# Two-layer graph network with edge-gated sum, degree-normalised aggregation and node normalisation

A Trainium2 kernel in raw Bass, and a series of changes to it. Each change is traced through the code, then its result is given.

The kernel first computes `h` for every node by matmul and Gelu and stores it in a DRAM table, while the first 30 edge tiles gather rows of `x` directly, turn them through `bank_a` into `x2T`, and get their `h` rows in `gath` from `product`. Each of two rounds walks the sorted edges in units of five tiles, the last one shorter: the gpsimd queue gathers rows, the vector engine builds `onehot` (and `msg` in the first round), and the tensor engine accumulates a group of three units into one of two `seg` banks. `schedule` interleaves with these units the `add` of each finished group into `sumT` and the phases of 13 node chunks, which apply the dense layers and normalisation. Engines are ordered by counting semaphores such as `s_seg`, `s_add` and `s_xrows_kept`. If a runtime flag shows that the sorted windows do not fit, a general path recomputes both rounds from the stored `h`.

## The inputs

The reference program's inputs, by name, type and shape:

~~~text
x: float32 [6250, 96]
src: int32 [106250]
dst: int32 [106250]
edge_attr_96: float32 [106250, 96]
L0_gnn_W_pre: float32 [96, 96]
L0_gnn_b_pre: float32 [96]
L0_gnn_W1: float32 [96, 96]
L0_gnn_b1: float32 [96]
L0_gnn_W2: float32 [96, 96]
L0_gnn_b2: float32 [96]
L1_gnn_W_lin: float32 [96, 96]
L1_gnn_b_lin: float32 [96]
L1_gnn_W_root: float32 [96, 96]
L1_gnn_b_root: float32 [96]
~~~

## The kernel

This version passes the check below.

~~~python
from contextlib import ExitStack
import concourse.bass as bass
from concourse import mybir
F32 = mybir.dt.float32
I32 = mybir.dt.int32
ALU = mybir.AluOpType
ACT = mybir.ActivationFunctionType
AX = mybir.AxisListType
P = 128
N_NODES, D = 6250, 96
N_EDGES = 106250
EPS = 1e-5
ROWS = 127
UT = 5
GU = 3
BODY_TILES = N_EDGES // ROWS
REM = N_EDGES - BODY_TILES * ROWS
UNITS = BODY_TILES // UT
TAILS = [ROWS] * (BODY_TILES - UNITS * UT) + [REM]
ALL_UNITS = UNITS + 1
COLS = BODY_TILES + 1
GROUPS = UNITS // GU + 1
GT = GU * UT
LAST_COL = (GROUPS - 1) * GT
WIN = 128
WINDOWS = -(-N_NODES // WIN)
GS, ES, MS = 8, 4, 6
EARLY = 6
EARLY_TILES = EARLY * UT
CT = 4
CN = CT * P
NT = -(-N_NODES // P)
NP = NT * P
CHUNKS = -(-NT // CT)
REST = N_NODES - (NT - 1) * P
BATCHES = -(-EARLY_TILES // CT)
XT_AT = (0, 1, 4, 8, CHUNKS)
SLACK = 700
PHASES = (10, 8)
LATER = 2
assert REM > 0 and NT == (CHUNKS - 1) * CT + 1 and UT * D <= 512 and EARLY <= GS
def needed(c):
    edges = -(-N_EDGES * CN * (c + 1) // N_NODES) + SLACK
    return min(-(-edges // (ROWS * GT)), GROUPS)
def group_of(u):
    return min(u // GU, GROUPS - 1)
def first_unit(g):
    return g * GU
def last_unit(g):
    return UNITS if g == GROUPS - 1 else g * GU + GU - 1
def sizes(u):
    return [ROWS] * UT if u < UNITS else TAILS
def schedule(phases):
    after = [[] for _ in range(ALL_UNITS)]
    rest = []
    added = [min(last_unit(g) + LATER, ALL_UNITS) for g in range(GROUPS)]
    for g in range(GROUPS):
        if added[g] < ALL_UNITS:
            after[added[g]].append(("add", g))
        else:
            rest.append(("add", g))
    for c in range(CHUNKS):
        start = added[needed(c) - 1]
        for p in range(phases):
            if start + p < ALL_UNITS and needed(c) < GROUPS - 1:
                after[start + p].append((p, c))
            elif c < CHUNKS - 2:
                rest.append((p, c))
    tail = [("add", GROUPS - 2)] * (("add", GROUPS - 2) in rest) + [x for x in rest if x[0] != "add"]
    two = [(p, CHUNKS - 2) for p in range(phases)]
    one = [(p, CHUNKS - 1) for p in range(phases)]
    last = [("add", GROUPS - 1)]
    tail += two[:2] + last if needed(CHUNKS - 2) < GROUPS else last + two[:2]
    for p in range(phases):
        tail += two[p + 2:p + 3] + one[p:p + 1]
    return after, tail
def build(nc, x, xT_in, src, dst, first, edge, edge_tail, W_pre, b_pre, W1, b1, W2, b2,
          WlinT, b_lin, WrootT, b_root, out):
    with ExitStack() as ctx:
        def sb(name, shape, dt=F32):
            return ctx.enter_context(nc.sbuf_tensor(name, shape, dt))
        def sem(name):
            return ctx.enter_context(nc.semaphore(name))
        def sems(name):
            return [sem(name + "_r0"), sem(name + "_r1")]
        table = [nc.dram_tensor("table_h", (NP, D), F32).ap(),
                 nc.dram_tensor("table_t", (NP, D), F32).ap()]
        xT = sb("xT", [D + 1, NP])
        sumT = sb("sumT", [D + 1, NP + WIN])
        x2 = sb("x2", [P, NT, D])
        root = sb("root", [P, NT, D])
        dinv = sb("dinv", [P, NT])
        srcs = sb("srcs", [P, COLS], I32)
        dsts = sb("dsts", [P, COLS], I32)
        base = sb("base", [P, GROUPS], I32)
        rel = sb("rel", [P, COLS])
        taken = sb("taken", [P, GROUPS])
        ident = sb("ident", [P, P])
        iota = sb("iota", [P, WIN])
        win_start = sb("win_start", [P, WINDOWS])
        w_pre = sb("w_pre", [D + 1, D])
        w1 = sb("w1", [D, D])
        b1c = sb("b1c", [D, 1])
        w2 = sb("w2", [D + 1, D])
        w_lin = sb("w_lin", [D + 1, D])
        w_root = sb("w_root", [D + 1, D])
        gath = sb("gath", [P, GS * UT, D])
        edg = sb("edg", [P, ES, UT, D])
        msg = sb("msg", [P, MS, UT, D + 1])
        onehot = sb("onehot", [P, MS, UT, WIN])
        colsT = sb("colsT", [D + 1, 2, CN])
        xc = sb("xc", [P, 2, CT, D])
        y1 = sb("y1", [D + 1, 2, CN])
        y2 = sb("y2", [P, 2, CT, D])
        z = sb("z", [P, 2, CT, D])
        x2c = sb("x2c", [P, 2, CT, D])
        x2T = sb("x2T", [D + 1, 2, CN])
        ship = sb("ship", [P, 2, CT, D])
        bns = sb("bns", [P, 2, CT, 6])
        mean = sb("mean", [P, 2, CT])
        gap = sb("gap", [P, 2, CT])
        gap_sq = sb("gap_sq", [P, 2, CT])
        spread = sb("spread", [P, 2, 2, CT])
        inv = sb("inv", [P, 2, 2, CT])
        slot_idx = sb("slot_idx", [P, UT], I32)
        dst_f = sb("dst_f", [P, UT])
        extent = sb("extent", [P, 6])
        worst = sb("worst", [1, 1])
        flag = sb("flag", [1, 1], I32)
        def bank(name, shape):
            return ctx.enter_context(nc.psum_tensor(name, shape, F32))
        segs = bank("segs", [P, 2, 512])
        bank_a, bank_b, bank_c = (bank(f"bank_{q}", [P, 512]) for q in "abc")
        bank_d = bank("bank_d", [P, 512])
        edg_ps = bank("edg_ps", [P, 2, 512])
        seg = segs[:, :, 0:WIN]
        area_a = (bank_a, segs[:, 0, WIN:2 * WIN])
        area_b = (bank_b, segs[:, 1, WIN:WIN + P])
        area_c = (bank_c, bank_d[:, 0:P])
        iota_ps = bank_d[:, 512 - WIN:512]
        s_pad = sem("s_pad")
        s_ones = sem("s_ones")
        s_init = sem("s_init")
        s_identz = sem("s_identz")
        s_const = sem("s_const")
        s_zero = sem("s_zero")
        s_xT = [sem(f"s_xT{q}") for q in range(4)]
        s_wpre = sem("s_wpre")
        s_src_early = sem("s_src_early")
        s_src = sem("s_src")
        s_dst = sem("s_dst")
        s_w = sem("s_w")
        s_rel = sem("s_rel")
        s_ext = sem("s_ext")
        s_extT = sem("s_extT")
        s_flag = sem("s_flag")
        s_hmm = sem("s_hmm")
        s_h = sem("s_h")
        s_tab = sems("s_tab")
        s_xrows = [sem(f"s_xrows{b}") for b in range(BATCHES)]
        s_xrows_turned = sem("s_xrows_turned")
        s_xrows_kept = sem("s_xrows_kept")
        s_gath = [[sem(f"s_gath{r}_{s}") for s in range(GS)] for r in range(2)]
        s_edge = [sem(f"s_edge{s}") for s in range(ES)]
        s_edge_ps = sem("s_edge_ps")
        s_msg = sem("s_msg")
        s_oh = sems("s_oh")
        s_seg = sems("s_seg")
        s_add = sems("s_add")
        s_cleared = sems("s_cleared")
        s_go = sem("s_go")
        s_lidx = sems("s_lidx")
        s_lgath = sems("s_lgath")
        s_ledge = sem("s_ledge")
        s_lmsg = sem("s_lmsg")
        s_ldst = sems("s_ldst")
        s_lrel = sems("s_lrel")
        s_loh = sems("s_loh")
        s_lseg = sems("s_lseg")
        s_ladd = sems("s_ladd")
        s_xc = [sem(f"s_xc{s}") for s in range(2)]
        s_x1 = sem("s_x1")
        s_y1mm = sem("s_y1mm")
        s_x1n = sem("s_x1n")
        s_y1 = sem("s_y1")
        s_y2mm = sem("s_y2mm")
        s_y2 = sem("s_y2")
        s_zx = sem("s_zx")
        s_z = sem("s_z")
        s_x2 = sem("s_x2")
        s_x2t = sem("s_x2t")
        s_x2T = sem("s_x2T")
        s_tmm = sem("s_tmm")
        s_rmm = sem("s_rmm")
        s_root = sem("s_root")
        s_t = sem("s_t")
        s_agg = sem("s_agg")
        s_aggn = sem("s_aggn")
        s_f1 = sem("s_f1")
        s_f2 = sem("s_f2")
        s_f3 = sem("s_f3")
        s_y = sem("s_y")
        s_out = [sem(f"s_out{s}") for s in range(2)]
        s_stat = sems("s_stat")
        s_mean = sems("s_mean")
        s_var = sems("s_var")
        s_sqrt = sems("s_sqrt")
        s_inv = sems("s_inv")
        s_shipped = [sem(f"s_shipped{s}") for s in range(2)]
        plans = [schedule(n) for n in PHASES]
        def go_round(r, unit, add, step):
            after, rest = plans[r]
            def follow(items):
                for what, i in items:
                    if what == "add":
                        add(i)
                    else:
                        step(what, i, i, i % 2, 1 if i == CHUNKS - 1 else CT)
            for u in range(ALL_UNITS):
                unit(u)
                follow(after[u])
            follow(rest)
        def again(r, step):
            for c in range(CHUNKS):
                n = CHUNKS + c
                for p in range(PHASES[r]):
                    step(p, n, c, n % 2, 1 if c == CHUNKS - 1 else CT)
        def nodes_of(c, tiles=CT):
            return slice(c * CN, c * CN + tiles * P)
        def tiles_of(c, tiles=CT):
            return slice(c * CT, c * CT + tiles)
        def flat(a):
            return a.rearrange("p t d -> p (t d)")
        def rows_of(tab, c, tiles):
            return tab[c * CN:c * CN + tiles * P, :].rearrange("(t p) d -> p t d", p=P)
        def by_tile(bank, tiles, d=D):
            return bank[:, 0:tiles * d].rearrange("p (t d) -> p t d", d=d)
        def per_node(v, tiles):
            return v.unsqueeze(2).to_broadcast([P, tiles, D])
        def gathers_before(r, u):
            from_unit = EARLY if r == 0 else 0
            return sum(16 * len(sizes(v)) for v in range(from_unit, u + 1) if v % GS == u % GS)
        def edges_landed(u):
            return sum(16 * (1 if v < UNITS else len(TAILS)) for v in range(u + 1) if v % ES == u % ES)
        def batch(b):
            return range(b * CT, min((b + 1) * CT, EARLY_TILES))
        def slot_tiles(u):
            s = u % GS
            return slice(s * UT, s * UT + len(sizes(u)))
        def left_flag(eng):
            eng.wait_ge(s_flag, 1)
            reg = eng.alloc_register("left_flag")
            eng.reg_load(reg, flag[0:1, 0:1])
            return reg
        block = ctx.enter_context(nc.Block())
        @block.sync
        def _(sp):
            sp.dma_start(w_pre[0:D, :], W_pre).then_inc(s_wpre, 16)
            for q in range(4):
                cols = slice(XT_AT[q] * CN, min(XT_AT[q + 1] * CN, N_NODES))
                sp.dma_start(xT[0:D, cols], xT_in[:, cols]).then_inc(s_xT[q], 16)
            sp.wait_ge(s_pad, 1)
            sp.dma_start(dsts[0:ROWS, 0:COLS - 1], dst[0]).then_inc(s_dst, 16)
            sp.dma_start(base[:], first.partition_broadcast(P)).then_inc(s_dst, 16)
            sp.dma_start(dsts[0:REM, COLS - 1:COLS], dst[1]).then_inc(s_dst, 16)
            sp.dma_start(srcs[0:ROWS, EARLY_TILES:COLS - 1], src[0][:, EARLY_TILES:]).then_inc(s_src, 16)
            sp.dma_start(srcs[0:REM, COLS - 1:COLS], src[1]).then_inc(s_src, 16)
            def store_h(c, tiles):
                sp.wait_ge(s_h, c + 1)
                sp.dma_start(rows_of(table[0], c, tiles), root[:, tiles_of(c, tiles), :]
                             ).then_inc(s_tab[0], 16)
            def load_edges(u):
                s = u % ES
                if u < UNITS:
                    sp.dma_start(edg[0:ROWS, s].rearrange("p j d -> p (j d)"),
                                 edge[u * ROWS:(u + 1) * ROWS, :]).then_inc(s_edge[s], 16)
                else:
                    for j, k in enumerate(TAILS):
                        sp.dma_start(edg[0:k, s, j, :], edge_tail[j * ROWS:j * ROWS + k, :]
                                     ).then_inc(s_edge[s], 16)
            for c in range(CHUNKS):
                store_h(c, CT if c < CHUNKS - 1 else 1)
            for u in range(ES):
                load_edges(u)
            for dst_tile, src_ap in ((w1[:], W1), (b1c[:], b1),
                                     (w2[0:D, :], W2), (w2[D:D + 1, :], b2),
                                     (w_lin[0:D, :], WlinT), (w_lin[D:D + 1, :], b_lin),
                                     (w_root[0:D, :], WrootT), (w_root[D:D + 1, :], b_root)):
                sp.dma_start(dst_tile, src_ap).then_inc(s_w, 16)
            def unit_0(u):
                if u + ES < ALL_UNITS:
                    sp.wait_ge(s_edge_ps, u + 1)
                    load_edges(u + ES)
            def step_0(p, n, c, s, tiles):
                if p == 0:
                    if n >= 2:
                        sp.wait_ge(s_zx, n - 1)
                    if tiles == CT:
                        sp.dma_start(xc[:, s], rows_of(x, c, CT)).then_inc(s_xc[s], 16)
                    else:
                        sp.dma_start(xc[0:REST, s, 0, :], x[N_NODES - REST:N_NODES, :]
                                     ).then_inc(s_xc[s], 16)
                if p == 9:
                    sp.wait_ge(s_t, n + 1)
                    sp.dma_start(rows_of(table[1], c, tiles), ship[:, s, 0:tiles, :]
                                 ).then_inc(s_shipped[s], 16)
            def step_1(p, n, c, s, tiles):
                if p == 7:
                    sp.wait_ge(s_y, n + 1)
                    if tiles == CT:
                        sp.dma_start(rows_of(out, c, CT), ship[:, s]).then_inc(s_out[s], 16)
                    else:
                        sp.dma_start(out[N_NODES - REST:N_NODES, :], ship[0:REST, s, 0, :]
                                     ).then_inc(s_out[s], 16)
            def nothing(i):
                pass
            flag_reg = left_flag(sp)
            go_round(0, unit_0, nothing, step_0)
            go_round(1, nothing, nothing, step_1)
            with sp.If_ne(flag_reg, 0):
                with sp.Fori(0, UNITS) as g:
                    sp.wait_ge(s_lmsg, g + 1)
                    sp.dma_start(edg[0:ROWS, 0].rearrange("p j d -> p (j d)"),
                                 edge[bass.ds(g * ROWS, ROWS), :]).then_inc(s_ledge, 16)
                sp.wait_ge(s_lmsg, UNITS + 1)
                for j, k in enumerate(TAILS):
                    sp.dma_start(edg[0:k, 0, j, :], edge_tail[j * ROWS:j * ROWS + k, :]
                                 ).then_inc(s_ledge, 16)
                again(0, step_0)
                again(1, step_1)
                for s in range(2):
                    sp.wait_ge(s_out[s], 16 * CHUNKS)
            sp.wait_ge(s_out[0], 16 * (CHUNKS // 2 + 1))
            sp.wait_ge(s_out[1], 16 * (CHUNKS // 2))
        @block.gpsimd
        def _(pool):
            pool.iota(iota[:], [[1, WIN]], base=0, channel_multiplier=0,
                      allow_small_or_imprecise_dtypes=True)
            pool.memset(ident[:], 0.0).then_inc(s_identz, 1)
            pool.wait_ge(s_identz, 1)
            pool.affine_select(out=ident[:], in_=ident[:], compare_op=ALU.not_equal, fill=1.0, base=0,
                               pattern=[[-1, P]], channel_multiplier=1).then_inc(s_const, 1)
            pool.wait_ge(s_src_early, 16)
            for t in range(EARLY_TILES):
                pool.indirect_dma_start(
                    gath[0:ROWS, t, :], None, x,
                    bass.IndirectOffsetOnAxis(ap=srcs[0:ROWS, t:t + 1], axis=0)
                ).then_inc(s_xrows[t // CT], 16)
            pool.iota(win_start[:], [[WIN, WINDOWS]], base=0, channel_multiplier=0,
                      allow_small_or_imprecise_dtypes=True).then_inc(s_const, 1)
            pool.wait_ge(s_src, 16 * 2)
            pool.wait_ge(s_tab[0], 16 * CHUNKS)
            def gather(r, u):
                if r == 0:
                    if u >= GS:
                        pool.wait_ge(s_msg, u - GS + 1)
                elif u >= GS:
                    pool.wait_ge(s_seg[1], group_of(u - GS) + 1)
                for j, k in enumerate(sizes(u)):
                    t = u * UT + j
                    pool.indirect_dma_start(
                        gath[0:k, u % GS * UT + j, :], None, table[r],
                        bass.IndirectOffsetOnAxis(ap=srcs[0:k, t:t + 1], axis=0)
                    ).then_inc(s_gath[r][u % GS], 16)
            for u in range(EARLY, ALL_UNITS):
                gather(0, u)
            pool.wait_ge(s_msg, ALL_UNITS)
            for s in range(2):
                pool.wait_ge(s_shipped[s], 16 * len(range(s, CHUNKS, 2)))
            for u in range(ALL_UNITS):
                gather(1, u)
            flag_reg = left_flag(pool)
            with pool.If_ne(flag_reg, 0):
                for r in range(2):
                    if r == 1:
                        for s in range(2):
                            pool.wait_ge(s_shipped[s], 16 * CHUNKS)
                    with pool.Fori(0, UNITS) as g:
                        pool.wait_ge(s_lidx[r], g + 1)
                        pool.sem_inc(s_go, 1)
                        for j in range(UT):
                            pool.indirect_dma_start(
                                gath[0:ROWS, j, :], None, table[r],
                                bass.IndirectOffsetOnAxis(ap=slot_idx[0:ROWS, j:j + 1], axis=0)
                            ).then_inc(s_lgath[r], 16)
                    pool.wait_ge(s_lidx[r], UNITS + 1)
                    for j, k in enumerate(TAILS):
                        pool.indirect_dma_start(
                            gath[0:k, j, :], None, table[r],
                            bass.IndirectOffsetOnAxis(ap=slot_idx[0:k, j:j + 1], axis=0)
                        ).then_inc(s_lgath[r], 16)
        @block.scalar
        def _(act):
            act.dma_start(srcs[0:ROWS, 0:EARLY_TILES], src[0][:, 0:EARLY_TILES]).then_inc(s_src_early, 16)
            act.dma_start(w_pre[D:D + 1, :], b_pre).then_inc(s_wpre, 16)
            for c in range(CHUNKS):
                tiles = CT if c < CHUNKS - 1 else 1
                act.wait_ge(s_hmm, c + 1)
                act.activation(flat(root[:, tiles_of(c, tiles), :]), (bank_b, bank_c)[c % 2][:, 0:tiles * D],
                               ACT.Gelu).then_inc(s_h, 1)
            act.wait_ge(s_init, 1)
            for b in range(BATCHES + 1):
                if b < BATCHES:
                    act.wait_ge(s_xrows_turned, b + 1)
                    cols = slice(0, len(batch(b)) * P)
                    act.copy(x2T[0:D, b % 2, cols].rearrange("d (t p) -> d t p", p=P)[:, :, 0:ROWS],
                             bank_a[0:D, cols].rearrange("d (t p) -> d t p", p=P)[:, :, 0:ROWS]
                             ).then_inc(s_xrows_kept, 1)
                if b > 0:
                    c = CHUNKS + b - 1
                    act.wait_ge(s_hmm, c + 1)
                    tiles = batch(b - 1)
                    act.activation(flat(gath[:, tiles.start:tiles.stop, :]),
                                   (bank_b, bank_c)[c % 2][:, 0:len(tiles) * D], ACT.Gelu
                                   ).then_inc(s_h, 1)
            def unit_0(u):
                s = u % ES
                act.wait_ge(s_edge[s], edges_landed(u))
                if u >= 2:
                    act.wait_ge(s_msg, u - 1)
                if u < UNITS:
                    act.copy(edg_ps[0:ROWS, u % 2, 0:UT * D], edg[0:ROWS, s].rearrange("p j d -> p (j d)")
                             ).then_inc(s_edge_ps, 1)
                else:
                    for j, k in enumerate(TAILS):
                        last = act.copy(edg_ps[0:k, u % 2, j * D:(j + 1) * D], edg[0:k, s, j, :])
                    last.then_inc(s_edge_ps, 1)
            def step_0(p, n, c, s, tiles):
                if p == 2:
                    act.wait_ge(s_y1mm, n + 1)
                    act.activation(y1[0:D, s, 0:tiles * P], area_a[tiles == 1][0:D, 0:tiles * P], ACT.Gelu,
                                   bias=b1c[:, 0:1]).then_inc(s_y1, 1)
                if p == 4:
                    act.wait_ge(s_y2mm, n + 1)
                    act.activation(flat(y2[:, s, 0:tiles]), area_b[tiles == 1][:, 0:tiles * D], ACT.Gelu
                                   ).then_inc(s_y2, 1)
                    act.wait_ge(s_var[0], n + 1)
                    act.activation(spread[:, s, :, 0:tiles], spread[:, s, :, 0:tiles], ACT.Sqrt
                                   ).then_inc(s_sqrt[0], 1)
                if p == 7:
                    act.wait_ge(s_x2t, n + 1)
                    act.copy(x2T[0:D, s, 0:tiles * P], area_a[tiles == 1][0:D, 0:tiles * P]).then_inc(s_x2T, 1)
                if p == 9:
                    act.copy(flat(x2[:, tiles_of(c, tiles), :]), flat(x2c[:, s, 0:tiles]))
                    act.wait_ge(s_rmm, n + 1)
                    act.copy(flat(root[:, tiles_of(c, tiles), :]), area_c[tiles == 1][:, 0:tiles * D]
                             ).then_inc(s_root, 1)
            def step_1(p, n, c, s, tiles):
                if p == 4:
                    act.wait_ge(s_var[1], n + 1)
                    act.activation(spread[:, s, 0, 0:tiles], spread[:, s, 0, 0:tiles], ACT.Sqrt
                                   ).then_inc(s_sqrt[1], 1)
            def nothing(i):
                pass
            flag_reg = left_flag(act)
            act.wait_ge(s_w, 8 * 16)
            act.wait_ge(s_tab[0], 16 * CHUNKS)
            go_round(0, unit_0, nothing, step_0)
            go_round(1, nothing, nothing, step_1)
            with act.If_ne(flag_reg, 0):
                for r in range(2):
                    with act.Fori(0, UNITS) as g:
                        act.wait_ge(s_ladd[r], g * WINDOWS + 1)
                        act.copy(slot_idx[0:ROWS, :], srcs[0:ROWS, bass.ds(g * UT, UT)]
                                 ).then_inc(s_lidx[r], 1)
                    act.wait_ge(s_ladd[r], UNITS * WINDOWS + 1)
                    act.copy(slot_idx[0:ROWS, 0:len(TAILS)], srcs[0:ROWS, UNITS * UT:COLS]
                             ).then_inc(s_lidx[r], 1)
                    again(r, (step_0, step_1)[r])
        def general_dve(dve, r, rows):
            dve.memset(sumT[:], 0.0).then_inc(s_cleared[r], 1)
            dve.wait_ge(s_cleared[r], 1)
            if r == 0:
                dve.wait_ge(s_const, 2)
                dve.sem_inc(s_lmsg, 1)
            dve.sem_inc(s_ladd[r], 1)
            def general_unit(g, ks):
                k, tiles = ROWS, len(ks)
                dve.wait_ge(s_ladd[r], g * WINDOWS + 1)
                dve.tensor_copy(dst_f[0:k, 0:tiles], dsts[0:k, bass.ds(g * UT, tiles)]).then_inc(s_ldst[r], 1)
                if r == 0:
                    dve.wait_ge(s_lgath[0], g * (16 * UT) + 16 * tiles)
                    dve.wait_ge(s_ledge, g * 16 + 16 * (tiles if ks is TAILS else 1))
                    if ks is TAILS:
                        for j, rows_j in enumerate(ks):
                            last = dve.tensor_tensor(msg[0:rows_j, 0, j, 0:D], gath[0:rows_j, j, :],
                                                     edg[0:rows_j, 0, j, :], ALU.mult)
                        last.then_inc(s_lmsg, 1)
                    else:
                        dve.tensor_tensor(msg[0:k, 0, 0:tiles, 0:D], gath[0:k, 0:tiles],
                                          edg[0:k, 0, 0:tiles], ALU.mult).then_inc(s_lmsg, 1)
                with dve.Fori(0, WINDOWS) as w:
                    dve.wait_ge(s_ldst[r], g + 1)
                    dve.wait_ge(s_ladd[r], g * WINDOWS + w + 1)
                    dve.tensor_scalar(rel[0:k, 0:tiles], dst_f[0:k, 0:tiles],
                                      win_start[0:k, bass.ds(w, 1)], None, ALU.subtract
                                      ).then_inc(s_lrel[r], 1)
                    dve.wait_ge(s_lrel[r], g * WINDOWS + w + 1)
                    dve.tensor_tensor(
                        onehot[0:k, 0, 0:tiles],
                        iota_ps[0:k].unsqueeze(1).to_broadcast([k, tiles, WIN]),
                        rel[0:k, 0:tiles].unsqueeze(2).to_broadcast([k, tiles, WIN]),
                        ALU.is_equal).then_inc(s_loh[r], 1)
                    dve.wait_ge(s_lseg[r], g * WINDOWS + w + 1)
                    dve.tensor_tensor(sumT[0:rows, bass.ds(w * WIN, WIN)],
                                      sumT[0:rows, bass.ds(w * WIN, WIN)],
                                      seg[0:rows, 0, :], ALU.add).then_inc(s_ladd[r], 1)
            with dve.Fori(0, UNITS) as g:
                general_unit(g, sizes(0))
            general_unit(UNITS, TAILS)
            dve.wait_ge(s_ladd[r], ALL_UNITS * WINDOWS + 1)
        def mean_and_var(dve, r, n, s, tiles, ready):
            dve.wait_ge(ready, n + 1)
            for t in range(tiles):
                last = dve.bn_stats(bns[:, s, t, :], z[:, s, t, :])
            last.then_inc(s_stat[r], 1)
            dve.wait_ge(s_stat[r], n + 1)
            even, dev_even, odd, dev_odd = (bns[:, s, 0:tiles, q] for q in (1, 2, 4, 5))
            m, g, q, v = mean[:, s, 0:tiles], gap[:, s, 0:tiles], gap_sq[:, s, 0:tiles], \
                spread[:, s, 0, 0:tiles]
            dve.tensor_tensor(m, even, odd, ALU.add)
            dve.tensor_tensor(g, even, odd, ALU.subtract)
            dve.tensor_tensor(v, dev_even, dev_odd, ALU.add).then_inc(s_mean[r], 1)
            dve.wait_ge(s_mean[r], n * 2 + 1)
            dve.tensor_scalar(m, m, 0.5, None, ALU.mult)
            dve.scalar_tensor_tensor(out=q, in0=g, scalar=0.25, in1=g, op0=ALU.mult, op1=ALU.mult)
            dve.tensor_scalar(v, v, 1.0 / D, EPS, ALU.mult, ALU.add).then_inc(s_mean[r], 1)
            dve.wait_ge(s_mean[r], n * 2 + 2)
            dve.tensor_tensor(v, v, q, ALU.add).then_inc(s_var[r], 1)
        def normalise(dve, s, tiles, to):
            for t in range(tiles):
                last = dve.tensor_scalar(to[:, s, t, :], z[:, s, t, :], mean[:, s, t:t + 1],
                                         inv[:, s, 0, t:t + 1], ALU.subtract, ALU.mult)
            return last
        def node_stage_0(dve, p, n, c, s, tiles):
            if p == 0:
                if n < CHUNKS:
                    dve.wait_ge(s_add[0], needed(c))
                if n >= 2:
                    dve.wait_ge(s_x1n, n - 1)
                dve.tensor_tensor(colsT[:, s, 0:tiles * P], sumT[:, nodes_of(c, tiles)],
                                  xT[:, nodes_of(c, tiles)], ALU.add).then_inc(s_x1, 1)
                dve.wait_ge(s_x1, n + 1)
                dve.memset(sumT[:, nodes_of(c, tiles)], 0.0).then_inc(s_zero, 1)
            if p == 3:
                dve.wait_ge(s_x1n, n + 1)
                dve.wait_ge(s_xc[s], n // 2 * 16 + 16)
                turned = by_tile(area_c[tiles == 1], tiles, D + 1)
                dve.tensor_scalar(spread[:, s, 1, 0:tiles], turned[:, :, D], -1.0, 1.0,
                                  ALU.add, ALU.max)
                dve.tensor_tensor(z[:, s, 0:tiles], xc[:, s, 0:tiles], turned[:, :, 0:D], ALU.add
                                  ).then_inc(s_zx, 1)
            if p == 4:
                dve.wait_ge(s_zx, n + 1)
                dve.wait_ge(s_y2, n + 1)
                dve.tensor_tensor(z[:, s, 0:tiles], z[:, s, 0:tiles], y2[:, s, 0:tiles], ALU.add
                                  ).then_inc(s_z, 1)
                mean_and_var(dve, 0, n, s, tiles, s_z)
            if p == 5:
                dve.wait_ge(s_sqrt[0], n + 1)
                dve.reciprocal(inv[:, s, :, 0:tiles], spread[:, s, :, 0:tiles]).then_inc(s_inv[0], 1)
                dve.wait_ge(s_inv[0], n + 1)
                if n >= 2:
                    dve.wait_ge(s_root, n - 1)
                normalise(dve, s, tiles, x2c).then_inc(s_x2, 1)
                dve.tensor_copy(dinv[:, tiles_of(c, tiles)], inv[:, s, 1, 0:tiles])
            if p == 9:
                dve.wait_ge(s_tmm, n + 1)
                if n >= 2:
                    dve.wait_ge(s_shipped[s], n // 2 * 16)
                dve.tensor_tensor(ship[:, s, 0:tiles], by_tile(area_b[tiles == 1], tiles),
                                  per_node(inv[:, s, 1, 0:tiles], tiles), ALU.mult).then_inc(s_t, 1)
        def node_stage_1(dve, p, n, c, s, tiles):
            if p == 0:
                if n < CHUNKS:
                    dve.wait_ge(s_add[1], needed(c))
                if n >= 2:
                    dve.wait_ge(s_aggn, n - 1)
                dve.tensor_copy(colsT[0:D, s, 0:tiles * P], sumT[0:D, nodes_of(c, tiles)]
                                ).then_inc(s_agg, 1)
            if p == 2:
                dve.wait_ge(s_aggn, n + 1)
                dve.tensor_tensor(z[:, s, 0:tiles], by_tile(area_b[tiles == 1], tiles),
                                  per_node(dinv[:, tiles_of(c, tiles)], tiles), ALU.mult
                                  ).then_inc(s_f1, 1)
                dve.wait_ge(s_f1, n + 1)
                dve.tensor_tensor(z[:, s, 0:tiles], z[:, s, 0:tiles], root[:, tiles_of(c, tiles), :],
                                  ALU.add).then_inc(s_f2, 1)
                dve.wait_ge(s_f2, n + 1)
                dve.scalar_tensor_tensor(out=flat(z[:, s, 0:tiles]), in0=flat(z[:, s, 0:tiles]),
                                         scalar=0.0, in1=flat(x2[:, tiles_of(c, tiles), :]),
                                         op0=ALU.max, op1=ALU.add).then_inc(s_f3, 1)
                mean_and_var(dve, 1, n, s, tiles, s_f3)
            if p == 5:
                dve.wait_ge(s_sqrt[1], n + 1)
                dve.reciprocal(inv[:, s, 0, 0:tiles], spread[:, s, 0, 0:tiles]).then_inc(s_inv[1], 1)
                if n == 0:
                    for q in range(2):
                        dve.wait_ge(s_shipped[q], 16 * len(range(q, CHUNKS, 2)))
                if n >= 2:
                    dve.wait_ge(s_out[s], n // 2 * 16)
                dve.wait_ge(s_inv[1], n + 1)
                normalise(dve, s, tiles, ship).then_inc(s_y, 1)
        @block.vector
        def _(dve):
            dve.memset(srcs[:, COLS - 1:COLS], 0)
            dve.memset(dsts[:, COLS - 1:COLS], N_NODES - 1)
            dve.memset(xT[:, N_NODES:NP], 0.0).then_inc(s_pad, 1)
            dve.wait_ge(s_pad, 1)
            for q in range(4):
                dve.memset(xT[D:D + 1, XT_AT[q] * CN:min(XT_AT[q + 1] * CN, NP)], 1.0).then_inc(s_ones, 1)
            dve.wait_ge(s_const, 1)
            dve.tensor_copy(iota_ps, iota[:])
            dve.memset(msg[:, :, :, D:D + 1], 1.0)
            dve.memset(y1[D:D + 1, :, :], 1.0)
            dve.memset(x2T[:], 1.0).then_inc(s_init, 1)
            taken_at = [0] + [needed(c) for c in range(CHUNKS)]
            for c in range(CHUNKS):
                if taken_at[c + 1] > taken_at[c]:
                    dve.memset(taken[:, taken_at[c]:taken_at[c + 1]], float(CN * c))
            dve.memset(sumT[:], 0.0).then_inc(s_zero, 1)
            dve.wait_ge(s_dst, 3 * 16)
            dve.memset(rel[:], 0.0).then_inc(s_rel, 1)
            dve.wait_ge(s_rel, 1)
            dve.tensor_tensor(
                rel[0:ROWS, 0:LAST_COL].rearrange("p (g j) -> p g j", j=GT),
                dsts[0:ROWS, 0:LAST_COL].rearrange("p (g j) -> p g j", j=GT),
                base[0:ROWS, 0:GROUPS - 1].unsqueeze(2).to_broadcast([ROWS, GROUPS - 1, GT]),
                ALU.subtract)
            dve.tensor_tensor(
                rel[0:ROWS, LAST_COL:COLS - 1], dsts[0:ROWS, LAST_COL:COLS - 1],
                base[0:ROWS, GROUPS - 1:GROUPS].to_broadcast([ROWS, COLS - 1 - LAST_COL]), ALU.subtract)
            dve.tensor_tensor(rel[0:REM, COLS - 1:COLS], dsts[0:REM, COLS - 1:COLS],
                              base[0:REM, GROUPS - 1:GROUPS], ALU.subtract)
            dve.tensor_tensor(taken[:], taken[:], base[:], ALU.subtract).then_inc(s_rel, 1)
            dve.wait_ge(s_rel, 2)
            dve.tensor_reduce(extent[:, 0:1], rel[:], AX.X, ALU.max)
            dve.tensor_reduce(extent[:, 1:2], rel[:], AX.X, ALU.min)
            dve.tensor_reduce(extent[:, 5:6], taken[:], AX.X, ALU.max).then_inc(s_ext, 1)
            dve.wait_ge(s_ext, 1)
            dve.tensor_scalar(extent[:, 3:4], extent[:, 0:1], -float(WIN - 1), None, ALU.add)
            dve.tensor_scalar(extent[:, 4:5], extent[:, 1:2], -1.0, None, ALU.mult).then_inc(s_ext, 1)
            dve.wait_ge(s_extT, 1)
            dve.tensor_reduce(worst[:], bank_a[0:1, 0:3 * P], AX.X, ALU.max).then_inc(s_ext, 1)
            dve.wait_ge(s_ext, 3)
            dve.tensor_scalar(flag[:], worst[:], 0.0, None, ALU.is_gt).then_inc(s_flag, 1)
            flag_reg = left_flag(dve)
            dve.wait_ge(s_zero, 1)
            dve.wait_ge(s_init, 1)
            for r in range(2):
                rows = (D + 1, D)[r]
                def unit(u, r=r):
                    s = u % MS
                    if u >= MS:
                        dve.wait_ge(s_seg[r], group_of(u - MS) + 1)
                    if u < UNITS:
                        dve.tensor_tensor(
                            onehot[0:ROWS, s], iota_ps[0:ROWS].unsqueeze(1).to_broadcast([ROWS, UT, WIN]),
                            rel[0:ROWS, u * UT:(u + 1) * UT].unsqueeze(2).to_broadcast([ROWS, UT, WIN]),
                            ALU.is_equal).then_inc(s_oh[r], 1)
                    else:
                        for j, k in enumerate(TAILS):
                            t = u * UT + j
                            last = dve.tensor_tensor(onehot[0:k, s, j, :], iota_ps[0:k, :],
                                                     rel[0:k, t:t + 1].to_broadcast([k, WIN]), ALU.is_equal)
                        last.then_inc(s_oh[r], 1)
                    if r == 1:
                        return
                    dve.wait_ge(s_edge_ps, u + 1)
                    if u < EARLY:
                        dve.wait_ge(s_h, CHUNKS - (-(u + 1) * UT // CT))
                    else:
                        dve.wait_ge(s_gath[0][u % GS], gathers_before(0, u))
                    if u < UNITS:
                        dve.tensor_tensor(
                            msg[0:ROWS, s, :, 0:D], gath[0:ROWS, slot_tiles(u), :],
                            edg_ps[0:ROWS, u % 2, 0:UT * D].rearrange("p (j d) -> p j d", d=D),
                            ALU.mult).then_inc(s_msg, 1)
                    else:
                        for j, k in enumerate(TAILS):
                            last = dve.tensor_tensor(msg[0:k, s, j, 0:D], gath[0:k, u % GS * UT + j, :],
                                                     edg_ps[0:k, u % 2, j * D:(j + 1) * D], ALU.mult)
                        last.then_inc(s_msg, 1)
                def add(g, r=r, rows=rows):
                    b = dve.value_load(base[0:1, g:g + 1], min_val=0, max_val=N_NODES - 1)
                    dve.wait_ge(s_seg[r], g + 1)
                    if g > 0:
                        dve.wait_ge(s_add[r], g)
                    dve.tensor_tensor(sumT[0:rows, bass.ds(b, WIN)], sumT[0:rows, bass.ds(b, WIN)],
                                      seg[0:rows, g % 2, :], ALU.add).then_inc(s_add[r], 1)
                def step(p, n, c, s, tiles, r=r):
                    (node_stage_0, node_stage_1)[r](dve, p, n, c, s, tiles)
                if r == 1:
                    dve.wait_ge(s_root, CHUNKS)
                    dve.wait_ge(s_zero, CHUNKS + 1)
                go_round(r, unit, add, step)
            with dve.If_ne(flag_reg, 0):
                for r in range(2):
                    def step_again(p, n, c, s, tiles, r=r):
                        (node_stage_0, node_stage_1)[r](dve, p, n, c, s, tiles)
                    general_dve(dve, r, (D + 1, D)[r])
                    again(r, step_again)
                    if r == 0:
                        dve.wait_ge(s_root, 2 * CHUNKS)
                        dve.wait_ge(s_zero, 2 * CHUNKS + 1)
        @block.tensor
        def _(pe):
            pe.wait_ge(s_wpre, 32)
            def product(bank, left_T, w, tiles):
                for t in range(tiles):
                    last = pe.matmul(bank[:, t * D:(t + 1) * D], left_T[:, t * P:(t + 1) * P], w[:],
                                     start=True, stop=True)
                return last
            for c in range(CHUNKS):
                tiles = CT if c < CHUNKS - 1 else 1
                if c in XT_AT:
                    pe.wait_ge(s_xT[XT_AT.index(c)], 16)
                    pe.wait_ge(s_ones, XT_AT.index(c) + 1)
                if c >= 2:
                    pe.wait_ge(s_h, c - 1)
                product((bank_b, bank_c)[c % 2], xT[:, c * CN:c * CN + tiles * P], w_pre, tiles
                        ).then_inc(s_hmm, 1)
            pe.wait_ge(s_const, 1)
            for b in range(BATCHES + 1):
                if b < BATCHES:
                    pe.wait_ge(s_xrows[b], 16 * len(batch(b)))
                    if b > 0:
                        pe.wait_ge(s_xrows_kept, b)
                    for t, tile in enumerate(batch(b)):
                        last = pe.transpose(bank_a[0:D, t * P:t * P + ROWS], gath[0:ROWS, tile, :],
                                            ident[0:ROWS, 0:ROWS])
                    last.then_inc(s_xrows_turned, 1)
                if b > 0:
                    c = CHUNKS + b - 1
                    pe.wait_ge(s_h, c - 1)
                    pe.wait_ge(s_xrows_kept, b)
                    product((bank_b, bank_c)[c % 2], x2T[:, (b - 1) % 2], w_pre, len(batch(b - 1))
                            ).then_inc(s_hmm, 1)
            pe.wait_ge(s_ext, 2)
            for q in range(3):
                last = pe.transpose(bank_a[0:1, q * P:(q + 1) * P], extent[:, 3 + q:4 + q], ident[:])
            last.then_inc(s_extT, 1)
            flag_reg = left_flag(pe)
            pe.wait_ge(s_w, 8 * 16)
            pe.wait_ge(s_init, 1)
            def freed(sem, n, tiles):
                before = n if tiles == CT else n - 1
                if before > 0:
                    pe.wait_ge(sem, before)
            def step_0(p, n, c, s, tiles):
                if p == 1:
                    pe.wait_ge(s_x1, n + 1)
                    freed(s_x2T, n, tiles)
                    pe.matmul(area_a[tiles == 1][0:D, 0:tiles * P], w1[:], colsT[0:D, s, 0:tiles * P],
                              start=True, stop=True).then_inc(s_y1mm, 1)
                    freed(s_root, n, tiles)
                    for t in range(tiles):
                        last = pe.transpose(area_c[tiles == 1][:, t * (D + 1):(t + 1) * (D + 1)],
                                            colsT[:, s, t * P:(t + 1) * P], ident[0:D + 1, 0:D + 1])
                    last.then_inc(s_x1n, 1)
                if p == 3:
                    pe.wait_ge(s_y1, n + 1)
                    freed(s_t, n, tiles)
                    product(area_b[tiles == 1], y1[:, s], w2, tiles).then_inc(s_y2mm, 1)
                if p == 6:
                    pe.wait_ge(s_x2, n + 1)
                    for t in range(tiles):
                        last = pe.transpose(area_a[tiles == 1][0:D, t * P:(t + 1) * P], x2c[:, s, t, :], ident[:])
                    last.then_inc(s_x2t, 1)
                if p == 8:
                    pe.wait_ge(s_x2T, n + 1)
                    product(area_b[tiles == 1], x2T[:, s], w_lin, tiles).then_inc(s_tmm, 1)
                    product(area_c[tiles == 1], x2T[:, s], w_root, tiles).then_inc(s_rmm, 1)
            def step_1(p, n, c, s, tiles):
                if p == 1:
                    pe.wait_ge(s_agg, n + 1)
                    freed(s_f1, n, tiles)
                    for t in range(tiles):
                        last = pe.transpose(area_b[tiles == 1][:, t * D:(t + 1) * D],
                                            colsT[0:D, s, t * P:(t + 1) * P], ident[0:D, 0:D])
                    last.then_inc(s_aggn, 1)
            def nothing(i):
                pass
            for r in range(2):
                rows = (D + 1, D)[r]
                def unit(u, r=r, rows=rows):
                    g = group_of(u)
                    pe.wait_ge(s_oh[r], u + 1)
                    if r == 0:
                        pe.wait_ge(s_msg, u + 1)
                    else:
                        pe.wait_ge(s_gath[1][u % GS], gathers_before(1, u))
                    if u == first_unit(g) and g >= 2:
                        pe.wait_ge(s_add[r], g - 1)
                    n = len(sizes(u))
                    for j, k in enumerate(sizes(u)):
                        values = msg[0:k, u % MS, j, 0:rows] if r == 0 else gath[0:k, u % GS * UT + j, 0:rows]
                        last = pe.matmul(seg[0:rows, g % 2, :], values, onehot[0:k, u % MS, j, :],
                                         start=(u == first_unit(g) and j == 0),
                                         stop=(u == last_unit(g) and j == n - 1))
                    if u == last_unit(g):
                        last.then_inc(s_seg[r], 1)
                go_round(r, unit, nothing, (step_0, step_1)[r])
            with pe.If_ne(flag_reg, 0):
                for r in range(2):
                    rows = (D + 1, D)[r]
                    def general_unit(g, ks, r=r, rows=rows):
                        tiles = len(ks)
                        with pe.Fori(0, WINDOWS) as w:
                            if r == 0:
                                pe.wait_ge(s_lmsg, g + 2)
                            else:
                                pe.wait_ge(s_lgath[1], g * (16 * UT) + 16 * tiles)
                            pe.wait_ge(s_loh[r], g * WINDOWS + w + 1)
                            pe.wait_ge(s_ladd[r], g * WINDOWS + w + 1)
                            for j, k in enumerate(ks):
                                values = msg[0:k, 0, j, 0:rows] if r == 0 else gath[0:k, j, 0:rows]
                                last = pe.matmul(seg[0:rows, 0, :], values, onehot[0:k, 0, j, :],
                                                 start=(j == 0), stop=(j == tiles - 1))
                            last.then_inc(s_lseg[r], 1)
                    with pe.Fori(0, UNITS) as g:
                        general_unit(g, sizes(0))
                    general_unit(UNITS, TAILS)
                    again(r, (step_0, step_1)[r])
def kernel(**inputs):
    import numpy as np
    import concourse.bacc as bacc
    from concourse.bass_utils import run_bass_kernel_spmd
    a = {k: np.asarray(v) for k, v in inputs.items()}
    def edge_columns(e):
        body = e[:BODY_TILES * ROWS].reshape(BODY_TILES, ROWS).T
        return body, e[BODY_TILES * ROWS:].reshape(REM, 1)
    src_body, src_tail = edge_columns(a["src"])
    dst_body, dst_tail = edge_columns(a["dst"])
    edge_body = a["edge_attr_96"][:UNITS * UT * ROWS].reshape(UNITS, UT, ROWS, D).transpose(0, 2, 1, 3)
    arrays = {
        "x": a["x"], "xT": a["x"].T,
        "src_body": src_body, "src_tail": src_tail, "dst_body": dst_body, "dst_tail": dst_tail,
        "first": a["dst"][::GT * ROWS][:GROUPS],
        "edge": edge_body.reshape(UNITS * ROWS, UT * D), "edge_tail": a["edge_attr_96"][UNITS * UT * ROWS:],
        "W_pre": a["L0_gnn_W_pre"], "b_pre": a["L0_gnn_b_pre"].reshape(1, D),
        "W1": a["L0_gnn_W1"], "b1": a["L0_gnn_b1"].reshape(D, 1),
        "W2": a["L0_gnn_W2"], "b2": a["L0_gnn_b2"].reshape(1, D),
        "WlinT": a["L1_gnn_W_lin"].T, "b_lin": a["L1_gnn_b_lin"].reshape(1, D),
        "WrootT": a["L1_gnn_W_root"].T, "b_root": a["L1_gnn_b_root"].reshape(1, D),
    }
    arrays = {k: np.ascontiguousarray(v) for k, v in arrays.items()}
    nc = bacc.Bacc("TRN2", target_bir_lowering=False, num_devices=1)
    d = {k: nc.dram_tensor(f"in_{k}", v.shape, mybir.dt.from_np(v.dtype), kind="ExternalInput").ap()
         for k, v in arrays.items()}
    out = nc.dram_tensor("out_y", (N_NODES, D), F32, kind="ExternalOutput").ap()
    build(nc, d["x"], d["xT"], (d["src_body"], d["src_tail"]), (d["dst_body"], d["dst_tail"]),
          d["first"], d["edge"], d["edge_tail"], d["W_pre"], d["b_pre"], d["W1"], d["b1"], d["W2"], d["b2"],
          d["WlinT"], d["b_lin"], d["WrootT"], d["b_root"], out)
    r = run_bass_kernel_spmd(nc, [{f"in_{k}": v for k, v in arrays.items()}], core_ids=[0])
    return r.results[0]["out_y"]
~~~

## The check

Each version is built for the chip and then run in the instruction-level simulator with its race detector on. The run must end, and the outputs must be finite and agree with the reference within bounds. A version can fail by a data race (a PSUM bank conflict among them), a semaphore race, a deadlock, NaN or inf, wrong values, a read of memory that it has not written, or a refusal by the build. The simulator fills memory that was never written with NaN and refuses most reads of bytes that still belong to an earlier tile.

## Change 1, to the kernel above

~~~diff
--- before.py
+++ after.py
@@ -613,7 +613,7 @@
             dve.tensor_copy(iota_ps, iota[:])
             dve.memset(msg[:, :, :, D:D + 1], 1.0)
             dve.memset(y1[D:D + 1, :, :], 1.0)
-            dve.memset(x2T[:], 1.0).then_inc(s_init, 1)
+            dve.memset(x2T[D:D + 1, :, :], 1.0).then_inc(s_init, 1)
             taken_at = [0] + [needed(c) for c in range(CHUNKS)]
             for c in range(CHUNKS):
                 if taken_at[c + 1] > taken_at[c]:
~~~

The change narrows the initial memset of `x2T` from the whole buffer to its row `D`, leaving `ROWS` at 127. Two things are to be checked: whether every column of `x2T` that `product` reads in the early batches has been written by then, and whether row `D` of `x2T` holds ones, ordered by `s_init`, before the first matmul that reads it.

The early copy on the scalar engine takes `[:, :, 0:ROWS]` of every `P`-wide tile. With `ROWS = 127` that writes columns 0 to 126 of rows 0 to 95, and the new memset writes row 96 alone. The only other writer of `x2T`, the `p == 7` copy, stands later in the scalar engine's stream. After `pe.wait_ge(s_xrows_kept, b)` with `b` at 1, `product` takes `x2T[:, (b - 1) % 2]`, and its first matmul reads `left_T[:, t * P:(t + 1) * P]`: 97 rows by 128 columns. Rows 0 to 95 of column 127 were never written, so this read breaks the check.

Row 96 is filled across both slots and the memset increments `s_init`. `act.wait_ge(s_init, 1)` precedes the copy whose `s_xrows_kept` the tensor engine awaits, so that place holds.

The Trainium skill ("TensorE: Matmul & The Clock Gate") gives the product as `lhsT.T @ rhs`. In `gath`, column 127 therefore reaches only partition 127, which `gath[0:ROWS, slot_tiles(u), :]` leaves out. A chip's output would not be harmed; the simulator's rule is broken.

Verdict: it reads memory that it has not written, or goes out of bounds.

Result: the version read memory that it had not written, or went out of bounds.

~~~text
RuntimeError: Attempt to read data for sbuf tensor x2T (id: 35) accessed memory that's partially uninitialized
~~~

## Change 2, to the kernel above

~~~diff
--- before.py
+++ after.py
@@ -10,7 +10,7 @@
 N_NODES, D = 6250, 96
 N_EDGES = 106250
 EPS = 1e-5
-ROWS = 127
+ROWS = 128
 UT = 5
 GU = 3
 BODY_TILES = N_EDGES // ROWS
@@ -403,9 +403,7 @@
                 if b < BATCHES:
                     act.wait_ge(s_xrows_turned, b + 1)
                     cols = slice(0, len(batch(b)) * P)
-                    act.copy(x2T[0:D, b % 2, cols].rearrange("d (t p) -> d t p", p=P)[:, :, 0:ROWS],
-                             bank_a[0:D, cols].rearrange("d (t p) -> d t p", p=P)[:, :, 0:ROWS]
-                             ).then_inc(s_xrows_kept, 1)
+                    act.copy(x2T[0:D, b % 2, cols], bank_a[0:D, cols]).then_inc(s_xrows_kept, 1)
                 if b > 0:
                     c = CHUNKS + b - 1
                     act.wait_ge(s_hmm, c + 1)
@@ -613,7 +611,7 @@
             dve.tensor_copy(iota_ps, iota[:])
             dve.memset(msg[:, :, :, D:D + 1], 1.0)
             dve.memset(y1[D:D + 1, :, :], 1.0)
-            dve.memset(x2T[:], 1.0).then_inc(s_init, 1)
+            dve.memset(x2T[D:D + 1, :, :], 1.0).then_inc(s_init, 1)
             taken_at = [0] + [needed(c) for c in range(CHUNKS)]
             for c in range(CHUNKS):
                 if taken_at[c + 1] > taken_at[c]:
~~~

The change raises `ROWS` from 127 to 128, copies whole column ranges from `bank_a` to `x2T`, and sets only row `D` of `x2T` to one. Two things are to be checked: whether the transposes into `bank_a` write every column the copy and `product` then read, and whether the recomputed `needed` and `schedule` place each `add` before the `s_add` wait that counts it.

Each early transpose writes `bank_a[0:D, t * P:t * P + ROWS]`, now 128 columns, so adjacent tiles leave no gap. The copy takes `cols = slice(0, len(batch(b)) * P)`: 512 columns for seven batches, 256 for the last, which holds tiles 28 and 29. `s_xrows_turned` orders the copy after the transposes, and `s_xrows_kept` orders `product` after the copy. `product` reads `len(batch(b - 1))` tiles, the same columns, and row 96 was set under `s_init`. Every byte read has been written.

`BODY_TILES` is 830, `UNITS` 166, `ALL_UNITS` 167, `GROUPS` 56. `needed(c)` is the ceiling of (8704(c+1)+700)/1920, but at most `GROUPS`: 5 for chunk 0, 51 for chunk 10, 55 for chunk 11, 56 for chunk 12. For chunks 0 to 10, phase 0 is appended to `after[added[needed(c) - 1]]` behind the `add` put there first, and lower groups come earlier. Add 54 stands in `after[166]`, ahead of the tail. Since 55 < 56, the tail runs `two[:2]`, add 55, then chunk 12 interleaved with the rest of chunk 11. Every `s_add` wait on the vector engine counts only adds already issued there.

Verdict: it passes the check.

Result: the version passed the check.

## Change 3, on top of change 2

This one passes the check and is taken as given; a later change starts from it.

~~~diff
--- before.py
+++ after.py
@@ -66,14 +66,18 @@
                 after[start + p].append((p, c))
             elif c < CHUNKS - 2:
                 rest.append((p, c))
-    tail = [("add", GROUPS - 2)] * (("add", GROUPS - 2) in rest) + [x for x in rest if x[0] != "add"]
-    two = [(p, CHUNKS - 2) for p in range(phases)]
+    ends = [("add", GROUPS - 2)] * (("add", GROUPS - 2) in rest)
+    ends += [x for x in rest if x[0] != "add"]
+    head = ends + [(p, CHUNKS - 2) for p in range(0)]
+    two = []
+    for p in range(phases):
+        two.append((p, CHUNKS - 2))
     one = [(p, CHUNKS - 1) for p in range(phases)]
-    last = [("add", GROUPS - 1)]
-    tail += two[:2] + last if needed(CHUNKS - 2) < GROUPS else last + two[:2]
+    last = [("add", GROUPS - 1)] if ("add", GROUPS - 1) in rest else []
+    body = two[:2] + last
     for p in range(phases):
-        tail += two[p + 2:p + 3] + one[p:p + 1]
-    return after, tail
+        body += two[p + 2:p + 3] + one[p:p + 1]
+    return after, head + body
 def build(nc, x, xT_in, src, dst, first, edge, edge_tail, W_pre, b_pre, W1, b1, W2, b2,
           WlinT, b_lin, WrootT, b_root, out):
     with ExitStack() as ctx:
~~~

## Change 4, on top of change 2

~~~diff
--- before.py
+++ after.py
@@ -403,7 +403,9 @@
                 if b < BATCHES:
                     act.wait_ge(s_xrows_turned, b + 1)
                     cols = slice(0, len(batch(b)) * P)
-                    act.copy(x2T[0:D, b % 2, cols], bank_a[0:D, cols]).then_inc(s_xrows_kept, 1)
+                    act.copy(x2T[0:D, b % 2, cols].rearrange("d (t p) -> d t p", p=P)[:, :, 0:ROWS],
+                             bank_a[0:D, cols].rearrange("d (t p) -> d t p", p=P)[:, :, 0:ROWS]
+                             ).then_inc(s_xrows_kept, 1)
                 if b > 0:
                     c = CHUNKS + b - 1
                     act.wait_ge(s_hmm, c + 1)
~~~

The change rewrites the scalar engine's early copy from `bank_a` to `x2T` as a per-tile view limited to columns `0:ROWS`. Two things are to be checked: whether `0:ROWS` covers every column of each `P`-wide tile of `x2T` that `product` reads, and whether the rearranged views of `x2T` and `bank_a` pair the same elements, including in the shorter last batch.

`ROWS` and `P` are both 128 in the version it starts from, so `[:, :, 0:ROWS]` keeps all 128 columns of each tile. The transposes write `bank_a[0:D, t * P:t * P + ROWS]`, also 128 columns per tile, and `s_xrows_turned` orders the copy behind them. `product` then reads columns `t * P` to `(t + 1) * P` of 97 rows, behind `s_xrows_kept`. Rows 0 to 95 come from the copy, and row 96 from the memset that `act.wait_ge(s_init, 1)` puts ahead of the copy. No column read is left unwritten.

Both operands use the pattern `"d (t p) -> d t p", p=P`, so element (d, t, p) is column 128t + p of row d on each side. The slices before it are the same `cols`. For batches 0 to 6, `cols` spans 512 columns and t runs over four tiles. `batch(7)` is tiles 28 and 29, so `cols` spans 256 columns and divides into two tiles exactly. `product` for that batch runs `len(batch(b - 1))`, two tiles. Each element lands in its own column.

Verdict: it passes the check.

Result: the version passed the check.

## Change 5, on top of change 3

~~~diff
--- before.py
+++ after.py
@@ -10,7 +10,7 @@
 N_NODES, D = 6250, 96
 N_EDGES = 106250
 EPS = 1e-5
-ROWS = 128
+ROWS = 127
 UT = 5
 GU = 3
 BODY_TILES = N_EDGES // ROWS
~~~

The change sets `ROWS` back to 127, keeping the rewritten tail of `schedule` and the whole-range copy into `x2T`. Two things are to be checked: whether the `s_add` wait for chunk `CHUNKS - 2` is satisfied by adds issued before `two[:2]`, and whether every column of `bank_a` read by the copy into `x2T` has been written by the transposes.

With `ROWS = 127`, `needed(11)` is 105148 over 127·15 = 1905, which rounds up to 56, equal to `GROUPS`. Add 54 stands in `after[166]` and add 55 in `last`, behind `two[:2]`. Phase 0 of chunk 11 therefore waits on the vector engine for `s_add[0]` at 56 when only 55 adds precede it. The 56th stands later in that same stream and can never be reached: a deadlock at the end of round 0.

Each transpose writes `bank_a[0:D, t * P:t * P + ROWS]`, columns 0 to 126 of its tile. The earlier products use only `bank_b` and `bank_c`. The copy `act.copy(x2T[0:D, b % 2, cols], bank_a[0:D, cols])` reads columns 0 to 511 for batch 0, and nothing before it writes column 127. This copy precedes `go_round`, so the unwritten read of `bank_a` is met before the deadlock.

On a chip that column would reach, in `gath`, only partition 127, which `gath[0:ROWS, slot_tiles(u), :]` leaves out; the deadlock would remain.

Verdict: it reads memory that it has not written, or goes out of bounds.

Result: the version read memory that it had not written, or went out of bounds.

~~~text
RuntimeError: Attempt to read data for psum tensor bank_a (id: 2) accessed memory that's partially uninitialized
~~~

## Change 6, on top of change 2

~~~diff
--- before.py
+++ after.py
@@ -611,7 +611,7 @@
             dve.tensor_copy(iota_ps, iota[:])
             dve.memset(msg[:, :, :, D:D + 1], 1.0)
             dve.memset(y1[D:D + 1, :, :], 1.0)
-            dve.memset(x2T[D:D + 1, :, :], 1.0).then_inc(s_init, 1)
+            dve.memset(x2T[:], 1.0).then_inc(s_init, 1)
             taken_at = [0] + [needed(c) for c in range(CHUNKS)]
             for c in range(CHUNKS):
                 if taken_at[c + 1] > taken_at[c]:
~~~

The change widens the initial memset of `x2T` from row `D` to the whole buffer. Two things are to be checked: whether `s_init` orders the memset before the scalar engine's first copy into `x2T`, and whether rows `0:D` of `x2T` hold copied values rather than the fill in every column whose product is used.

The vector engine issues `dve.memset(x2T[:], 1.0).then_inc(s_init, 1)`, and the scalar engine passes `act.wait_ge(s_init, 1)` before its early-batch loop. The increment belongs to the memset itself, so the first copy starts only after the fill has finished. The later `p == 7` copies follow in the same scalar stream. No copied value can be overwritten by the wider fill.

With `ROWS = 128` the transposes write 128 columns per tile of `bank_a`, and the copy moves `cols` whole into rows 0 to 95: 512 columns for seven batches, 256 for the two tiles of the last. `product` reads exactly `len(batch(b - 1))` tiles behind `s_xrows_kept`. Slot 0 is rewritten by batch 2 only after the scalar engine's wait for `s_hmm` at 14, the product of batch 0. In round 0, the `p == 7` copy writes `0:tiles * P` before `s_x2T` releases the `p == 8` products over the same columns. Only row 96 keeps the fill, and there one is the value wanted for the bias row.

Verdict: it passes the check.

Result: the version passed the check.
